# A change to a kernel

A Trainium2 kernel in raw Bass. Each change is traced through the code before it is run; then its result is given, and at the end why.

## The inputs

From the reference program:

~~~python
kernel_name = 'mk_metaformer_d1_conv_nchw768_r4_69ce9d'
~~~

The reference program's inputs, by name, type and shape:

~~~text
x: float32 [8, 192, 16, 16]
L0_conv_Wq: float32 [192, 192]
L0_conv_Wk: float32 [192, 192]
L0_conv_Wv: float32 [192, 192]
L0_conv_Wb: float32 [192, 12]
L0_conv_Wo: float32 [192, 192]
L0_ffn_router_w: float32 [192, 8]
L0_ffn_w_gate: float32 [8, 192, 192]
L0_ffn_w_up: float32 [8, 192, 192]
L0_ffn_w_down: float32 [8, 192, 192]
L0_ffn_ws_gate: float32 [192, 768]
L0_ffn_ws_up: float32 [192, 768]
L0_ffn_ws_down: float32 [768, 192]
L0_ffn_sg_w: float32 [192, 1]
L0_ffn_sg_b: float32 [1]
~~~

## The kernel

This version passes the check below. Parts that the changes do not touch are left out, as marked.

~~~python
import concourse.bass as bass
from concourse import mybir
from contextlib import ExitStack
F32, F32R = mybir.dt.float32, mybir.dt.float32r
ALU = mybir.AluOpType
ACT = mybir.ActivationFunctionType
X = mybir.AxisListType.X
NB, C, L = 8, 192, 256
NH, D = 12, 16
T = 16
NC = L // T
P = 128
C0, C1 = P, C - P
BP, BR, HP, HX = 4, 2, 6, 2
G = HP * D
E, H, HS = 8, 192, 768
UN = E + HS // H
HID = UN * H
KT = HID // P
GRP = [(0, 4), (4, 8), (8, 12), (12, 16), (16, 18)]
NG = len(GRP)
RING = 4
NQK, NVB = 2 * C, C + NH
EARLY = 14
FIRST = 4
LN_EXP = "natural_log_exp_and_others"
def build(nc, x, Wq, Wk, Wv, Wb, Wo, router_w, w_gate, w_up, w_down, ws_gate, ws_up, ws_down, sg_w, sg_b, out):
    ctx = ExitStack()
    with ctx:
        def sb(name, shape, dtype=F32):
            return ctx.enter_context(nc.sbuf_tensor(name, shape, dtype))
        place = {}
        def fixed(name, shape, dtype):
            place[name] = -(-nc.sbuf_base // 32) * 32, shape
            ctx.enter_context(nc.sbuf_tensor(name + "_area", shape, F32))
            return nc.alloc_sbuf_tensor_at(name, shape, dtype, offset=place[name][0])
        def view(name):
            return nc.alloc_sbuf_tensor_at(name + "_unsplit", place[name][1], F32, offset=place[name][0])
        def sem(name):
            return ctx.enter_context(nc.semaphore(name))
        kq_dram = nc.dram_tensor("kq_scratch", [NC, 2, BP, HX, BR, T, G], F32, kind="Internal").ap()
        Whi0 = sb("Whi0", [C0, UN, 2 * H], F32R)
        Wlo0, W1 = fixed("Wlo0", [P, UN, 2 * H], F32R), fixed("W1", [P, UN, 2 * H], F32R)
        raw0, raw1 = view("Wlo0"), view("W1")
        xT0 = sb("xT0", [C0, NB, L])
# ... lines 46 to 60 left out
        rstd_1 = sb("rstd_1", [P, 1])
        h = sb("h", [P, C])
        hT0, hT1 = sb("hT0", [C0, P]), sb("hT1", [C1, P])
        zc = sb("zc", [P, NH])
        qk = sb("qk", [P, 2, HX, HP, D])
        sq = sb("sq", [P, 2, HX, HP, D])
        v = sb("v", [P, HP, HX, D])
        ss, ez, lns, inv = sb("ss", [P, 24]), sb("ez", [P, NH]), sb("lns", [P, 36]), sb("inv", [P, 36])
        ksc = sb("ksc", [P, HX, HP])
        kqn = sb("kqn", [P, 2, HX, G])
        vn = sb("vn", [P, HP, HX, D])
        vT = sb("vT", [P, 2, HP, BR, T])
        KB = sb("KB", [P, BR, T, HP, D])
        QB = sb("QB", [P, BR, T, HP, D])
        Pr = sb("Pr", [P, BR, T, HP, D + 1])
        SH = sb("SH", [P, T, BR, HP, D])
        PQ = sb("PQ", [P, T // 2 * BR * HP, D])
        oT = sb("oT", [P, HP, BR, T])
        otok = sb("otok", [P, C])
        oc0, oc1 = sb("oc0", [C0, P]), sb("oc1", [C1, P])
        st2, mv2 = sb("st2", [P, 6]), sb("mv2", [P, 2])
        ve2, rstd2, nmr2 = sb("ve2", [P, 1]), sb("rstd2", [P, 1]), sb("nmr2", [P, 1])
        h2 = sb("h2", [P, C])
        h2T = sb("h2T", [P, 2 * P])
        hiT, loT = sb("hiT", [P, 2, 2 * P], F32R), sb("loT", [P, 2, 2 * P], F32R)
        negmax, prob = sb("negmax", [P, 1]), sb("prob", [P, E + 1])
        gt, eq, rank = sb("gt", [P, E, E]), sb("eq", [P, E, E]), sb("rank", [P, E])
        sel, den, rden, coef = sb("sel", [P, E]), sb("den", [P, 2]), sb("rden", [P, 2]), sb("coef", [P, 1])
        gate = sb("gate", [P, 2, UN])
        sg, ug = sb("sg", [P, RING, H]), sb("ug", [P, RING, H])
        hid = sb("hid", [P, HID // 2])
        hidT = sb("hidT", [P, 2, 4, P])
        res = sb("res", [P, C])
        bank = [ctx.enter_context(nc.psum_tensor(f"bank{i}", [P, 512], F32)) for i in range(8)]
        bA, bU, bDn = bank[0], bank[2], bank[3]
        bQK = bFa = bank[1]
        TT = bU[:, 0:2 * BR * G].rearrange("p (i b h d) -> p i b h d", i=2, b=BR, h=HP)
        u = bU[:, 2 * BR * G:2 * BR * (G + HP)].rearrange("p (i b h) -> p i b h", i=2, b=BR)
        bUp, bHt = bank[4:6], bank[6:8]
        s_whi, s_wlo0, s_w1, s_clear = (sem(n) for n in (
            "weights_hi_ready", "weights_lo0_ready", "weights_1_ready", "zeros_ready"))
        s_split = sem("tokens_split")
        s_wp, s_wo, s_wr, s_wd = (sem(n) for n in ("wp_in", "wo_in", "wr_in", "wd_in"))
        s_wu = [sem("up_weights0_in"), sem("up_weights1_in")]
        s_x = [sem("x_first_in"), sem("x_rest_in")]
        s_const, s_zero, s_id, s_low = sem("consts_ready"), sem("state_zero"), sem("ident_ready"), sem("lower_ready")
        s_sgb = sem("sgb_ready")
        s_chain = sem("dve_chain")
        s_pool = sem("pool_chain")
        s_act = sem("act_chain")
        s_xs, s_xT, s_st1, s_rs1, s_nm1, s_h, s_xh = (sem(n) for n in (
            "xs_ready", "xT_ready", "stats1_ready", "rstd1_ready", "nmr1_ready", "h_ready", "xh_ready"))
        s_hTp, s_hT, s_qk, s_vb, s_z, s_qks, s_vs, s_sq, s_ss, s_inv = (sem(n) for n in (
            "hT_psum_ready", "hT_ready", "qk_ready", "vb_ready", "z_ready", "qk_silu_ready", "v_silu_ready",
            "squares_ready", "norms_ready", "inv_ready"))
        s_kn, s_qn, s_vn, s_vT, s_place = (sem(n) for n in (
            "k_normed", "q_normed", "v_normed", "vT_ready", "v_placed"))
        s_scr = sem("scratch_written")
        s_KB, s_QB = [sem("KB_half0_in"), sem("KB_half1_in")], [sem("QB_half0_in"), sem("QB_half1_in")]
        s_state, s_pq, s_oT = sem("states_ready"), sem("states_read"), sem("o_summed")
        s_otok, s_ocp, s_oc, s_y, s_st2, s_rs2, s_nm2, s_h2 = (sem(n) for n in (
            "o_by_token", "oc_psum_ready", "oc_ready", "y_ready", "stats2_ready", "rstd2_ready", "nmr2_ready", "h2_ready"))
        s_h2Tp, s_h2T, s_lg, s_nmx, s_pr, s_gate = (sem(n) for n in (
            "h2T_psum_ready", "h2T_ready", "logits_ready", "negmax_ready", "probs_ready", "gates_ready"))
        s_up, s_ug, s_hid = sem("up_ready"), sem("unit_copied"), sem("hidden_ready")
        s_ht, s_htc, s_dg = sem("hidT_psum_ready"), sem("hidT_ready"), sem("down_group_done")
        s_rs_1, s_x1 = sem("one_plus_rstd1_ready"), sem("x1_ready")
        s_res, s_outp, s_outc, s_out = sem("res_ready"), sem("outT_psum_ready"), sem("out_copied"), sem("out_written")
        block = ctx.enter_context(nc.Block())
        def chunks(eng, step):
            def stages(c):
                return dict(X=c + 3, A=c + 2, A2=c + 1, R=c, Fa=c - 1, Fb=c - 2, Fc=c - 3)
            def edge(c):
                step(c, c % 2, {k: n for k, n in stages(c).items() if 0 <= n < NC})
            for c in range(-3, 4):
                edge(c)
            with eng.Fori(0, 4) as k:
                for j in range(2):
                    c = eng.snap(k * 2 + (4 + j))
                    step(c, j, stages(c))
            for c in range(12, NC + 3):
                edge(c)
        def old(w, n):
            return not isinstance(n, int) or n >= 0
        free = [b[:, i * 2 * H:(i + 1) * 2 * H] for b, n in (
            (hid[:, :], 3), (sg[:, :, :].rearrange("p r h -> p (r h)"), 2), (ug[:, :, :].rearrange("p r h -> p (r h)"), 2),
            (hidT[:, :, :, :].rearrange("p a k t -> p (a k t)"), 2)) for i in range(n)]
        def turn_bank(g):
            return g % 2
        @block.sync
        def _(sp):
            def scratch(a):
                sp.wait_ge(s_kn, a + 1)
                sp.wait_ge(s_qn, a + 1)
                for t in range(2):
                    for bp in range(BP):
                        sp.dma_start(kq_dram[bass.ds(a, 1), t, bp].rearrange("z x b i g -> (b i) (z x) g"),
                                     kqn[32 * bp:32 * bp + 32, t]).then_inc(s_scr, 16)
            def spread(a):
                sp.wait_ge(s_scr, (a + 1) * 128)
                for half in range(2):
                    lo, hi = half * (T // 2), (half + 1) * (T // 2)
                    for t, B, arrived, read, n in ((0, KB, s_KB, s_state, 1), (1, QB, s_QB, s_pq, 2)):
                        if old(0, a if not isinstance(a, int) else a - 1):
                            sp.wait_ge(read, a * (2 * n) - n + n * half)
                        for br in range(BR):
                            sp.dma_start(B[:, br, lo:hi].rearrange("p i h d -> p (i h d)"),
                                         kq_dram[bass.ds(a, 1), t, :, :, br, lo:hi].rearrange("z b x i g -> (z b x) (i g)")
                                         .unsqueeze(1).to_broadcast([BP * HX, D, T // 2 * G])).then_inc(arrived[half], 16)
            def load_x(i, lo, hi):
                sp.dma_start(xT0[:, :, lo:hi], x[:, 0:C0, lo:hi].rearrange("b c l -> c b l")).then_inc(s_x[i], 16)
                sp.dma_start(xT1[:, :, lo:hi], x[:, C0:C, lo:hi].rearrange("b c l -> c b l")).then_inc(s_x[i], 16)
            def load_up(i, to, lo, hi):
                for half, we, ws in ((0, w_gate, ws_gate), (H, w_up, ws_up)):
                    sp.dma_start(to[:, 0:E, half:half + H], we[:, lo:hi, :].rearrange("e c h -> c e h")).then_inc(s_wu[i], 16)
                    sp.dma_start(to[:, E:UN, half:half + H], ws[lo:hi, :].rearrange("c (s h) -> c s h", h=H)).then_inc(s_wu[i], 16)
            def store(lo, hi):
                sp.dma_start(out[:, 0:C0, lo:hi].rearrange("b c l -> c b l"), xT0[:, :, lo:hi]).then_inc(s_out, 16)
                sp.dma_start(out[:, C0:C, lo:hi].rearrange("b c l -> c b l"), xT1[:, :, lo:hi]).then_inc(s_out, 16)
            def load():
                load_x(0, 0, FIRST * T)
# ... lines 182 to 194 left out
            def load_later():
                load_x(1, FIRST * T, L)
                load_up(1, raw1[0:C1], C0, C)
                load_up(1, raw1[C1:P], C0, C)
                ke = E * H // P
                sp.dma_start(Wd[:, 0:ke, :], w_down.rearrange("e h c -> (e h) c").rearrange("(k p) c -> p k c", p=P)).then_inc(s_wd, 16)
                sp.dma_start(Wd[:, ke:KT, :], ws_down.rearrange("(k p) c -> p k c", p=P)).then_inc(s_wd, 16)
            def step(c, par, on):
                if "A2" in on:
                    scratch(on["A2"])
                    spread(on["A2"])
                if isinstance(c, int) and c == -1:
                    load_later()
                if isinstance(c, int) and on.get("Fc") == EARLY:
                    sp.wait_ge(s_outc, EARLY)
                    store(0, EARLY * T)
# ... lines 211 to 216 left out
        def _(pe):
            mm, tr = nc.tensor.matmul, nc.tensor.transpose
            def project(dst, a0, a1, w0, w1):
                mm(dst, a0, w0, start=True, stop=False)
                return mm(dst, a1, w1, start=False, stop=True)
            def turn(b, src):
                tr(b[:, 0:P], src[:, 0:C0], ident[:, :])
                return tr(b[0:C1, P:2 * P], src[:, C0:C], ident[:, :])
            def A_x(a):
                pe.wait_ge(s_xs, a + 1)
                if old(0, a if not isinstance(a, int) else a - 1):
                    pe.wait_ge(s_z, a)
                    pe.wait_ge(s_vs, a)
                tr(bA[:, 0:C0], xs0[:, :, :].rearrange("c b t -> c (b t)"), ident[:, :])
                tr(bA[:, C0:C], xs1.rearrange("c b t -> c (b t)"), ident[C1:P, C1:P]).then_inc(s_xT, 1)
            def A_h(a):
                pe.wait_ge(s_xh, a + 1)
                turn(bA, h).then_inc(s_hTp, 1)
            def A_proj(a, first=False):
                if first:
                    pe.wait_ge(s_wp, 8 * 16)
                pe.wait_ge(s_hT, a + 1)
                if old(0, a if not isinstance(a, int) else a - 4):
                    pe.wait_ge(s_nmx, a - 3)
                    pe.wait_ge(s_pr, a - 3)
                project(bQK[:, 0:NQK], hT0[:, :], hT1[:, :], Wp0[:, 0:NQK], Wp1[:, 0:NQK]).then_inc(s_qk, 1)
                project(bA[:, 0:NVB], hT0[:, :], hT1[:, :], Wp0[:, NQK:], Wp1[:, NQK:]).then_inc(s_vb, 1)
            def Fa_o(f):
                pe.wait_ge(s_otok, f + 1)
                pe.wait_ge(s_qks, f + 4 if not isinstance(f, int) else min(f + 4, NC))
                turn(bFa, otok).then_inc(s_ocp, 1)
            def Fa_y(f, first):
                if first:
                    pe.wait_ge(s_wo, 32)
                pe.wait_ge(s_oc, f + 1)
                mm(bFa[:, 0:C], ident[:, :], xh[:, bass.ds(f, 1), :].rearrange("p z c -> p (z c)"), start=True, stop=False)
                mm(bFa[:, 0:C], oc0[:, :], Wo0[:, :], start=False, stop=False)
                mm(bFa[:, 0:C], oc1[:, :], Wo1[:, :], start=False, stop=True).then_inc(s_y, 1)
            def Fa_h(f):
                pe.wait_ge(s_h2, f + 1)
                tr(bFa[:, 0:P], h2[:, 0:C0], ident[:, :])
                tr(bFa[0:C1, P:2 * P], h2[:, C0:C], ident[:, :])
                mm(bFa[C1:P, P:2 * P], h2[:, C0:C], ident[:, :], start=True, stop=True).then_inc(s_h2Tp, 1)
            def Fa_logits(f, first):
                if first:
                    pe.wait_ge(s_wr, 80)
                pe.wait_ge(s_h2T, f + 1)
                project(bFa[:, 0:E + 1], h2T[:, 0:P], h2T[0:C1, P:2 * P], Wr0[:, :], Wr1[:, :]).then_inc(s_lg, 1)
            def Fb_up(f, fp, n, first):
                if first and n == 0:
                    pe.wait_ge(s_wlo0, UN)
                    pe.wait_ge(s_w1, UN)
                if n == 0:
                    pe.wait_ge(s_split, f + 1)
                if n >= 2 or not isinstance(f, int) or f >= 1:
                    pe.wait_ge(s_ug, f * UN + (n - 1))
                to = bUp[n % 2][:, 0:2 * H]
                mm(to, hiT[:, fp, 0:P], Whi0[:, n], start=True, stop=False)
                mm(to, hiT[:, fp, 0:P], Wlo0[:, n], start=False, stop=False)
                mm(to, loT[:, fp, 0:P], Whi0[:, n], start=False, stop=False)
                mm(to, hiT[:, fp, P:2 * P], W1[:, n], start=False, stop=False)
                mm(to, loT[:, fp, P:2 * P], W1[:, n], start=False, stop=True).then_inc(s_up, 1)
            def Fb_turn(f, g):
                lo, hi = GRP[g]
                pe.wait_ge(s_hid, f * UN + -(-hi * P // H))
                if g >= 2:
                    pe.wait_ge(s_htc, f * NG + (g - 1))
                elif g == 0 and (not isinstance(f, int) or f >= 1):
                    pe.wait_ge(s_htc, f * NG)
                for k in range(lo, hi):
                    last = tr(bHt[turn_bank(g)][:, (k - lo) * P:(k - lo + 1) * P], hid[:, k % (KT // 2) * P:(k % (KT // 2) + 1) * P],
                              ident[:, :])
                last.then_inc(s_ht, 1)
            def Fb_down(f, fp, g, first):
                lo, hi = GRP[g]
                if first and g == 0:
                    pe.wait_ge(s_wd, 32)
                pe.wait_ge(s_htc, f * NG + (g + 1))
                if g == 0 and (not isinstance(f, int) or f >= 1):
                    pe.wait_ge(s_outc, f)
                if g == 0:
                    pe.wait_ge(s_x1, f + 1)
                    mm(bDn[:, 0:C], ident[:, :], xh[:, bass.ds(f, 1), :].rearrange("p z c -> p (z c)"), start=True, stop=False)
                for k in range(lo, hi):
                    last = mm(bDn[:, 0:C], hidT[:, turn_bank(g), k - lo, :], Wd[:, k, :], start=False, stop=(k == KT - 1))
                last.then_inc(s_dg, 1)
            def Fc_out(f):
                pe.wait_ge(s_res, f + 1)
                turn(bDn, res).then_inc(s_outp, 1)
            def step(c, par, on):
                X_, A, Fa, Fb, Fc = (on.get(k) for k in ("X", "A", "Fa", "Fb", "Fc"))
                first = isinstance(c, int)
                def do(n, fn, *args):
                    if n is not None:
                        fn(n, *args)
                def up(*ns):
                    for n in ns:
                        do(Fb, Fb_up, par, n, first and Fb == 0)
                def ht(g):
                    do(Fb, Fb_turn, g)
                def dn(g):
                    do(Fb, Fb_down, par, g, first and Fb == 0)
                do(A, A_h)
                do(Fc, Fc_out)
                up(0, 1)
                do(A, A_proj, first and A == 0)
                up(2, 3)
                do(Fa, Fa_o)
                up(4)
                do(Fa, Fa_y, first and Fa == 0)
                ht(0)
                up(5, 6)
                dn(0)
                do(Fa, Fa_h)
                ht(1)
                up(7)
                do(X_, A_x)
                do(Fa, Fa_logits, first and Fa == 0)
                up(8)
                dn(1)
                ht(2)
                up(9, 10, 11)
                ht(3)
                dn(2)
                ht(4)
                dn(3)
                dn(4)
            pe.wait_ge(s_id, 2)
            chunks(pe, step)
        @block.scalar
        def _(act):
            f = nc.scalar.activation
            n = [0]
            def chained(ins):
                n[0] += 1
                ins.then_inc(s_act, 1)
                act.wait_ge(s_act, n[0])
            def A_xs(a):
                if old(0, a if not isinstance(a, int) else a - 1):
                    act.wait_ge(s_xT, a)
                if isinstance(a, int) and a == FIRST:
                    act.wait_ge(s_x[1], 32)
                at = a * T
                f(xs0[:, :, :], xT0[:, :, bass.ds(at, T)], ACT.Copy)
                f(xs1, xT1[:, :, bass.ds(at, T)], ACT.Copy).then_inc(s_xs, 1)
            def A_h(a):
                act.wait_ge(s_nm1, a + 1)
                f(h[:, :], bA[:, 0:C], ACT.Identity, scale=rstd1[:, 0:1], bias=nmr1[:, 0:1]).then_inc(s_h, 1)
                act.wait_ge(s_rs_1, a + 1)
                f(xh[:, bass.ds(a, 1), :].rearrange("p z c -> p (z c)"), bA[:, 0:C], ACT.Identity, scale=rstd_1[:, 0:1],
                  bias=nmr1[:, 0:1]).then_inc(s_xh, 1)
            def A_hT(a):
                act.wait_ge(s_hTp, a + 1)
                f(hT0[:, :], bA[:, 0:P], ACT.Copy)
                f(hT1[:, :], bA[0:C1, P:2 * P], ACT.Copy).then_inc(s_hT, 1)
            def A_silu(a):
                act.wait_ge(s_qk, a + 1)
# ... lines 374 to 377 left out
                f(qk[:, 0], bQK[:, 0:C].rearrange("p (h x d) -> p x h d", h=HP, x=HX), ACT.Silu)
                f(qk[:, 1], bQK[:, C:2 * C].rearrange("p (h x d) -> p x h d", h=HP, x=HX), ACT.Silu).then_inc(s_qks, 1)
                act.wait_ge(s_vb, a + 1)
                act.wait_ge(s_z, a + 1)
                if old(0, a if not isinstance(a, int) else a - 1):
                    act.wait_ge(s_vn, a)
                f(v[:, :, :, :].rearrange("p h x d -> p (h x d)"), bA[:, 0:C], ACT.Silu).then_inc(s_vs, 1)
                act.wait_ge(s_qks, a + 1)
                f(sq[:, :, :, :, :].rearrange("p t x h d -> p (t x h d)"), qk[:, :, :, :, :].rearrange("p t x h d -> p (t x h d)"),
                  ACT.Square).then_inc(s_sq, 1)
            def A_inv(a):
# ... lines 389 to 396 left out
                if old(0, a if not isinstance(a, int) else a - 1):
                    act.wait_ge(s_kn, a)
                    act.wait_ge(s_qn, a)
                    act.wait_ge(s_vn, a)
                f(inv[:, :], lns[:, :], ACT.Exp, scale=-0.5).then_inc(s_inv, 1)
            def place(a, par, half):
                if half == 0:
                    act.wait_ge(s_vT, a + 1)
                if old(0, a if not isinstance(a, int) else a - 1):
                    act.wait_ge(s_state, a * 2 - 1 + half)
                lo = half * (T // 2)
                f(Pr[:, :, lo:lo + T // 2, :, D], vT[:, par, :, :, lo:lo + T // 2].rearrange("p h b i -> p b i h"),
                  ACT.Copy, scale=-1.0).then_inc(s_place, 1)
            def Fa_oc(q):
                act.wait_ge(s_ocp, q + 1)
                f(oc0[:, :], bFa[:, 0:P], ACT.Copy)
                f(oc1[:, :], bFa[0:C1, P:2 * P], ACT.Copy).then_inc(s_oc, 1)
            def Fa_x1(q):
                act.wait_ge(s_st2, q + 1)
                f(xh[:, bass.ds(q, 1), :].rearrange("p z c -> p (z c)"), bFa[:, 0:C], ACT.Copy).then_inc(s_x1, 1)
            def Fa_h(q):
                act.wait_ge(s_nm2, q + 1)
                if old(0, q if not isinstance(q, int) else q - 1):
                    act.wait_ge(s_h2Tp, q)
                f(h2[:, :], bFa[:, 0:C], ACT.Identity, scale=rstd2[:, 0:1],
                  bias=nmr2[:, 0:1]).then_inc(s_h2, 1)
            def Fa_hT(q, fp):
                act.wait_ge(s_h2Tp, q + 1)
                if old(0, q if not isinstance(q, int) else q - 1):
                    act.wait_ge(s_split, q)
                if old(0, q if not isinstance(q, int) else q - 2):
                    act.wait_ge(s_up, q * UN - UN)
                f(h2T[:, :], bFa[:, 0:2 * P], ACT.Copy)
                f(hiT[:, fp], bFa[:, 0:2 * P], ACT.Copy).then_inc(s_h2T, 1)
            def Fa_exp(q):
                act.wait_ge(s_nmx, q + 1)
                if old(0, q if not isinstance(q, int) else q - 1):
                    act.wait_ge(s_gate, q)
                f(prob[:, 0:E], bFa[:, 0:E], ACT.Exp, bias=negmax[:, 0:1])
                f(prob[:, E:E + 1], bFa[:, E:E + 1], ACT.Exp, scale=-1.0, bias=neg_sgb[:, 0:1]).then_inc(s_pr, 1)
            def weights_hi0(m):
                if m == 0:
                    act.wait_ge(s_wu[0], 4 * 16)
                f(Whi0[:, m], raw0[:, m], ACT.Copy).then_inc(s_whi, 1)
            def weights_hi1(m):
                if m == 0:
                    act.wait_ge(s_wu[1], 8 * 16)
                    act.wait_ge(s_clear, len(free))
                if m >= len(free):
                    act.wait_ge(s_w1, m - len(free) + 1)
                f(free[m % len(free)][C1:P].bitcast(F32R), raw1[C1:P, m], ACT.Copy).then_inc(s_whi, 1)
            def unit(q, fp, m):
                act.wait_ge(s_up, q * UN + (m + 1))
                if m >= RING or not isinstance(q, int) or q >= 1:
                    act.wait_ge(s_hid, q * UN + (m + 1 - RING))
                if m == 0:
                    act.wait_ge(s_gate, q + 1)
                f(sg[:, m % RING], bUp[m % 2][:, 0:H], ACT.Silu)
                f(ug[:, m % RING], bUp[m % 2][:, H:2 * H], ACT.Copy, scale=gate[:, fp, m:m + 1]).then_inc(s_ug, 1)
            def hidden(q, g):
                lo, hi = GRP[g]
                act.wait_ge(s_ht, q * NG + (g + 1))
                if g >= 2:
                    act.wait_ge(s_dg, q * NG + (g - 1))
                elif g == 0 and (not isinstance(q, int) or q >= 1):
                    act.wait_ge(s_dg, q * NG)
                w = (hi - lo) * P
                f(hidT[:, turn_bank(g)].rearrange("p k t -> p (k t)")[:, 0:w], bHt[turn_bank(g)][:, 0:w], ACT.Copy).then_inc(s_htc, 1)
            def Fc_res(q):
                act.wait_ge(s_dg, q * NG + NG)
                if old(0, q if not isinstance(q, int) else q - 1):
                    act.wait_ge(s_outp, q)
                f(res[:, :], bDn[:, 0:C], ACT.Copy).then_inc(s_res, 1)
            def Fc_out(q):
                act.wait_ge(s_outp, q + 1)
                at = q * T
                f(xT0[:, :, bass.ds(at, T)], bDn[:, 0:P].rearrange("c (b t) -> c b t", b=NB), ACT.Copy)
                f(xT1[:, :, bass.ds(at, T)], bDn[0:C1, P:2 * P].rearrange("c (b t) -> c b t", b=NB), ACT.Copy).then_inc(s_outc, 1)
            def step(c, par, on):
                X_, A, A2, R, Fa, Fb, Fc = (on.get(k) for k in ("X", "A", "A2", "R", "Fa", "Fb", "Fc"))
                if n[0]:
                    act.sem_clear(s_act)
                    n[0] = 0
                def do(q, fn, *args):
                    if q is not None:
                        fn(q, *args)
                def units(*ms):
                    for m in ms:
                        do(Fb, unit, par, m)
                        if isinstance(c, int) and c == 1:
                            weights_hi1(m)
                def hT(g):
                    do(Fb, hidden, g)
                do(A, A_h)
                do(Fc, Fc_res)
                do(R, place, par, 1)
                units(0)
                do(A, A_hT)
                units(1)
                do(A, A_silu)
                units(2)
                do(X_, A_xs)
                do(Fa, Fa_oc)
                units(3)
                do(Fc, Fc_out)
                units(4)
                hT(0)
                units(5)
                do(Fa, Fa_x1)
                units(6)
                do(Fa, Fa_h)
                do(A2, place, 1 - par, 0)
                do(Fa, Fa_hT, 1 - par)
                hT(1)
                units(7)
                do(A, A_inv)
                if isinstance(c, int) and Fa == 0:
                    act.wait_ge(s_sgb, 1)
                do(Fa, Fa_exp)
                units(8)
                hT(2)
                units(9, 10, 11)
                hT(3)
                hT(4)
                if isinstance(c, int) and c == -1:
                    for m in range(UN):
                        weights_hi0(m)
# ... lines 524 to 528 left out
        def _(pool):
            tt = nc.gpsimd.tensor_tensor
            n = [0]
            def chained(ins):
                n[0] += 1
                ins.then_inc(s_pool, 1)
                pool.wait_ge(s_pool, n[0])
            def rstd(a, ready, mv, ve, out_, eps, done, used):
                pool.wait_ge(ready, a + 1)
                if old(0, a if not isinstance(a, int) else a - 1):
                    pool.wait_ge(used, a)
                chained(tt(ve[:, :], mv[:, 1:2], eps[:, :], ALU.add))
                tt(out_[:, :], ve[:, :], neg_half[:, :], ALU.pow).then_inc(done, 1)
            def A_rstd(a):
                rstd(a, s_st1, mv1, ve1, rstd1, eps6, s_rs1, s_h)
                pool.wait_ge(s_rs1, a + 1)
                if old(0, a if not isinstance(a, int) else a - 1):
                    pool.wait_ge(s_xh, a)
                tt(rstd_1[:, :], rstd1[:, :], one[:, :], ALU.add).then_inc(s_rs_1, 1)
            def A_norm(a):
                pool.wait_ge(s_inv, a + 1)
                if old(0, a if not isinstance(a, int) else a - 1):
                    pool.wait_ge(s_scr, a * 128)
                    pool.wait_ge(s_vT, a)
                tt(kqn[:, 1].rearrange("p x (h d) -> p (x h) d", d=D), qk[:, 0].rearrange("p x h d -> p (x h) d"),
                   inv[:, 0:12].unsqueeze(2).to_broadcast([P, NH, D]), ALU.mult).then_inc(s_qn, 1)
                pool.wait_ge(s_vs, a + 1)
                tt(vn[:, :, :, :].rearrange("p h x d -> p (h x) d"), v[:, :, :, :].rearrange("p h x d -> p (h x) d"),
                   inv[:, 24:36].unsqueeze(2).to_broadcast([P, NH, D]), ALU.mult).then_inc(s_vn, 1)
            def products(c, half, part):
                if part == 0:
# ... lines 560 to 565 left out
                tt(PQ[:, at * BR * HP:(at + n) * BR * HP].rearrange("p (i b h) d -> p i b (h d)", i=n, b=BR),
                   SH[:, lo:lo + n].rearrange("p i b h d -> p i b (h d)"),
                   QB[:, :, lo:lo + n].rearrange("p b i h d -> p i b (h d)"), ALU.mult).then_inc(s_pq, 1)
                if part == 1:
                    pool.wait_ge(s_pq, c * 4 + (2 * half + 2))
            def sums(c, half, w):
                chained(tt(PQ[:, :, 0:w], PQ[:, :, 0:w], PQ[:, :, w:2 * w], ALU.add))
            def rest(c, half):
                lo = half * (T // 2)
                sums(c, half, 4)
                sums(c, half, 2)
                if half == 0 and old(0, c if not isinstance(c, int) else c - 1):
                    pool.wait_ge(s_otok, c)
                s = PQ[:, :, 0:2].rearrange("p (i b h) d -> p i b h d", i=T // 2, b=BR)
                tt(oT[:, :, :, lo:lo + T // 2].rearrange("p h b i -> p i b h"), s[:, :, :, :, 0], s[:, :, :, :, 1],
                   ALU.add).then_inc(s_oT, 1)
            def weights_lo0(m):
                pool.wait_ge(s_whi, m + 1)
                tt(Wlo0[:, m], raw0[:, m], Whi0[:, m].bitcast(F32), ALU.subtract).then_inc(s_wlo0, 1)
            def weights_1(m):
                pool.wait_ge(s_whi, UN + m + 1)
                tt(W1[:, m], raw1[:, m], free[m % len(free)], ALU.subtract).then_inc(s_w1, 1)
            def split(q, fp):
                pool.wait_ge(s_h2T, q + 1)
                tt(loT[:, fp], h2T[:, :], hiT[:, fp].bitcast(F32), ALU.subtract).then_inc(s_split, 1)
            def hidden(q, m):
                pool.wait_ge(s_ug, q * UN + (m + 1))
                if m >= UN // 2 or not isinstance(q, int) or q >= 1:
                    last = ((m - UN // 2) % UN + 1) * H - 1
                    g = [lo * P <= last < hi * P for lo, hi in GRP].index(True)
                    pool.wait_ge(s_ht, q * NG + (g + 1 - (0 if m >= UN // 2 else NG)))
                r = m % (UN // 2)
                tt(hid[:, r * H:(r + 1) * H], sg[:, m % RING], ug[:, m % RING], ALU.mult).then_inc(s_hid, 1)
            def step(c, par, on):
                X_, A2, R, Fa, Fb = (on.get(k) for k in ("X", "A2", "R", "Fa", "Fb"))
                Fo = None if isinstance(c, int) and c == NC else Fa
                if n[0]:
                    pool.sem_clear(s_pool)
                    n[0] = 0
                def do(q, fn, *args):
                    if q is not None:
                        fn(q, *args)
                def units(*ms):
                    for m in ms:
                        do(Fb, hidden, m)
                        if isinstance(c, int) and c == 1:
                            weights_1(m)
                do(A2, A_norm)
                do(Fo, products, 1, 0)
                do(Fo, products, 1, 1)
                do(Fo, sums, 1, 8)
                do(Fo, rest, 1)
                units(0, 1, 2, 3, 4)
                do(Fa, rstd, s_st2, mv2, ve2, rstd2, eps5, s_rs2, s_h2)
                units(5)
                do(R, products, 0, 0)
                do(R, products, 0, 1)
                do(Fa, split, 1 - par)
                units(6, 7)
                do(R, sums, 0, 8)
                do(X_, A_rstd)
                units(8, 9, 10)
                do(R, rest, 0)
                units(11)
                if isinstance(c, int) and c == -1:
                    for m in range(UN):
                        weights_lo0(m)
# ... lines 633 to 648 left out
        def _(dve):
            tt, ts = nc.vector.tensor_tensor, nc.vector.tensor_scalar
            n = [0]
            def count(ins):
                n[0] += 1
                ins.then_inc(s_chain, 1)
                return s_chain, n[0]
            def stats(src, st, mv, done):
                dve.wait_ge(*count(nc.vector.bn_stats(st[:, :], src)))
                nc.vector.bn_aggr(mv[:, :], st[:, :]).then_inc(done, 1)
            def A_stats(a):
                dve.wait_ge(s_xT, a + 1)
                if old(0, a if not isinstance(a, int) else a - 1):
                    dve.wait_ge(s_rs1, a)
                    dve.wait_ge(s_nm1, a)
                stats(bA[:, 0:C], st1, mv1, s_st1)
            def nmr(a, mv, rs, out_, rs_ready, used, done):
                dve.wait_ge(rs_ready, a + 1)
                if old(0, a if not isinstance(a, int) else a - 1):
                    dve.wait_ge(used, a)
                nc.vector.scalar_tensor_tensor(out=out_[:, :], in0=mv[:, 0:1], scalar=-1.0, in1=rs[:, :], op0=ALU.mult,
                                               op1=ALU.mult).then_inc(done, 1)
            def A_z(a):
                dve.wait_ge(s_vb, a + 1)
                if old(0, a if not isinstance(a, int) else a - 1):
                    dve.wait_ge(s_inv, a)
                ts(zc[:, :], bA[:, C:C + NH], -40.0, None, ALU.max).then_inc(s_z, 1)
            def A_ss(a):
                dve.wait_ge(s_sq, a + 1)
                if old(0, a if not isinstance(a, int) else a - 1):
                    dve.wait_ge(s_inv, a)
                nc.vector.tensor_reduce(ss[:, :], sq[:, :, :, :, :].rearrange("p t x h d -> p (t x h) d"), X, ALU.add).then_inc(s_ss, 1)
            def A_kn(a):
                dve.wait_ge(s_inv, a + 1)
                if old(0, a if not isinstance(a, int) else a - 1):
                    dve.wait_ge(s_scr, a * 128)
                w = count(tt(ksc[:, :, :], inv[:, 12:24].rearrange("p (x h) -> p x h", x=HX),
                             inv[:, 24:36].rearrange("p (h x) -> p x h", x=HX), ALU.mult))
                dve.wait_ge(*w)
                tt(kqn[:, 0].rearrange("p x (h d) -> p (x h) d", d=D), qk[:, 1].rearrange("p x h d -> p (x h) d"),
                   ksc[:, :, :].rearrange("p x h -> p (x h)").unsqueeze(2).to_broadcast([P, NH, D]), ALU.mult).then_inc(s_kn, 1)
            def A_vT(a, par):
                dve.wait_ge(s_vn, a + 1)
                if old(0, a if not isinstance(a, int) else a - 2):
                    dve.wait_ge(s_place, a * 2 - 2)
                nc.vector.transpose(vT[:, par].rearrange("p h b i -> p (h b i)"), vn[:, :, :, :].rearrange("p h x d -> p (h x d)")).then_inc(s_vT, 1)
            def Fa_otok(q):
                dve.wait_ge(s_oT, q * 2 + 2)
                if old(0, q if not isinstance(q, int) else q - 1):
                    dve.wait_ge(s_ocp, q)
                nc.vector.transpose(otok[:, :], oT[:, :, :, :].rearrange("p h b i -> p (h b i)")).then_inc(s_otok, 1)
            def last_out():
                dve.wait_ge(s_QB[1], NC * 32)
                dve.wait_ge(s_oT, 2 * NC - 1)
                w = count(tt(PQ[:, :, :].rearrange("p (i b h) d -> p i b (h d)", i=T // 2, b=BR),
                             SH[:, T // 2:T].rearrange("p i b h d -> p i b (h d)"),
                             QB[:, :, T // 2:T].rearrange("p b i h d -> p i b (h d)"), ALU.mult))
                for n in (8, 4, 2):
                    dve.wait_ge(*w)
                    w = count(tt(PQ[:, :, 0:n], PQ[:, :, 0:n], PQ[:, :, n:2 * n], ALU.add))
                dve.wait_ge(*w)
                two = PQ[:, :, 0:2].rearrange("p (i b h) d -> p i b h d", i=T // 2, b=BR)
                tt(oT[:, :, :, T // 2:T].rearrange("p h b i -> p i b h"), two[:, :, :, :, 0], two[:, :, :, :, 1],
                   ALU.add).then_inc(s_oT, 1)
            def Fa_stats(q):
                dve.wait_ge(s_y, q + 1)
                if old(0, q if not isinstance(q, int) else q - 1):
                    dve.wait_ge(s_rs2, q)
                    dve.wait_ge(s_nm2, q)
                stats(bFa[:, 0:C], st2, mv2, s_st2)
            def Fa_max(q):
                dve.wait_ge(s_lg, q + 1)
                nc.vector.tensor_reduce(negmax[:, :], bFa[:, 0:E], X, ALU.max, negate=True).then_inc(s_nmx, 1)
            def Fa_gates(q, fp):
                pe_, po = prob[:, 0:E].unsqueeze(2).to_broadcast([P, E, E]), prob[:, 0:E].unsqueeze(1).to_broadcast([P, E, E])
                w = {}
                def rank1():
                    dve.wait_ge(s_pr, q + 1)
                    if old(0, q if not isinstance(q, int) else q - 2):
                        dve.wait_ge(s_ug, q * UN - UN)
                    w["dif"] = count(tt(gt[:, :, :], po, pe_, ALU.subtract))
                    count(ts(den[:, 1:2], prob[:, E:E + 1], 1.0, None, ALU.add))
                def rank2():
                    dve.wait_ge(*w["dif"])
                    w["eq"] = count(nc.vector.scalar_tensor_tensor(out=eq[:, :, :], in0=gt[:, :, :], scalar=0.0, in1=lower[:, :, :],
                                                                   op0=ALU.is_equal, op1=ALU.mult))
                def rank3():
                    dve.wait_ge(*w["eq"])
                    w["gt"] = count(nc.vector.scalar_tensor_tensor(out=gt[:, :, :], in0=gt[:, :, :], scalar=0.0, in1=eq[:, :, :],
                                                                   op0=ALU.is_gt, op1=ALU.add))
                def rank4():
                    dve.wait_ge(*w["gt"])
                    w["rank"] = count(nc.vector.tensor_reduce(rank[:, :], gt[:, :, :], X, ALU.add))
                def pick():
                    dve.wait_ge(*w["rank"])
                    w["sel"] = count(nc.vector.scalar_tensor_tensor(out=sel[:, :], in0=rank[:, :], scalar=2.0, in1=prob[:, 0:E],
                                                                    op0=ALU.is_lt, op1=ALU.mult))
                def total():
                    dve.wait_ge(*w["sel"])
                    w["den"] = count(nc.vector.tensor_reduce(den[:, 0:1], sel[:, :], X, ALU.add))
                def recip():
                    dve.wait_ge(*w["den"])
                    w["rden"] = count(nc.vector.reciprocal(rden[:, :], den[:, :]))
                def coefs():
                    dve.wait_ge(*w["rden"])
                    w["om"] = count(ts(coef[:, :], rden[:, 1:2], -1.0, 1.0, ALU.mult, ALU.add))
                    count(ts(gate[:, fp, E:UN], one[:, 0:1].to_broadcast([P, UN - E]), rden[:, 1:2], None, ALU.mult))
                def coef2():
                    dve.wait_ge(*w["om"])
                    w["co"] = count(tt(coef[:, :], coef[:, :], rden[:, 0:1], ALU.mult))
                def last():
                    dve.wait_ge(*w["co"])
                    ts(gate[:, fp, 0:E], sel[:, :], coef[:, 0:1], None, ALU.mult).then_inc(s_gate, 1)
                return [rank1, rank2, rank3, rank4, pick, total, recip, coefs, coef2, last]
            def negate_sgb():
                dve.wait_ge(s_wr, 80)
                ts(neg_sgb[:, :], sgb[:, :], -1.0, None, ALU.mult).then_inc(s_sgb, 1)
            def step(c, par, on):
                X_, A, A2, R, Fa, Fb, Fc = (on.get(k) for k in ("X", "A", "A2", "R", "Fa", "Fb", "Fc"))
                gates = Fa_gates(Fa, 1 - par) if Fa is not None else []
                def others(done):
                    def after(n, q, fn, *args):
                        if done == n and q is not None:
                            fn(q, *args)
                    if done == 0 and isinstance(c, int) and c == NC:
                        last_out()
                    after(16, A2, A_kn)
                    after(22, A2, A_vT, 1 - par)
                    after(24, A, A_z)
                    after(26, Fa, Fa_otok)
                    after(34, Fa, Fa_stats)
                    after(39, Fa, nmr, mv2, rstd2, nmr2, s_rs2, s_h2, s_nm2)
                    after(41, A, A_ss)
                    after(48, X_, A_stats)
                    after(50, Fa, Fa_max)
                    if 0 <= done - 54 < len(gates):
                        gates[done - 54]()
                    if done == 63 and isinstance(c, int) and c == 0:
                        negate_sgb()
                    after(64, X_, nmr, mv1, rstd1, nmr1, s_rs1, s_xh, s_nm1)
                if R is None:
                    for k in range(4 * T):
                        others(k)
                if R is not None:
# ... lines 793 to 801 left out
                        def each(fn, waits):
                            got = []
                            for br in range(BR):
                                if waits[br] is not None:
                                    dve.wait_ge(*waits[br])
                                got.append(fn(br))
                            return got
# ... lines 809 to 815 left out
                        def grow(br):
                            ins = tt(SH[:, i, br], prev[:, br], TT[:, i % 2, br], ALU.add)
                            if i % (T // 2) == T // 2 - 1 and br == BR - 1:
                                ins.then_inc(s_state, 1)
                                return s_state, c * 2 + (i // (T // 2) + 1)
                            return count(ins)
# ... lines 822 to 835 left out
_INS = ['x', 'L0_conv_Wq', 'L0_conv_Wk', 'L0_conv_Wv', 'L0_conv_Wb', 'L0_conv_Wo', 'L0_ffn_router_w', 'L0_ffn_w_gate',
        'L0_ffn_w_up', 'L0_ffn_w_down', 'L0_ffn_ws_gate', 'L0_ffn_ws_up', 'L0_ffn_ws_down', 'L0_ffn_sg_w', 'L0_ffn_sg_b']
def kernel(**inputs):
# ... lines 839 to 844 left out
    for name in _INS:
# ... lines 846 to 849 left out
        args.append(nc.dram_tensor(f"in_{name}_dram", a.shape, _mybir.dt.from_np(a.dtype), kind="ExternalInput").ap())
    o = nc.dram_tensor("out_0_dram", (NB, C, L), _mybir.dt.float32, kind="ExternalOutput").ap()
# ... lines 852 to 855 left out
~~~

## The check

Each version is built for the chip and then run in the instruction-level simulator with its race detector on. The run must end, and the outputs must be finite and agree with the reference within bounds. A version can fail by a data race, a semaphore race, a deadlock, NaN or inf, wrong values, a read of memory that it has not written, or a refusal by the build. The simulator fills memory that was never written with NaN and refuses most reads of bytes that still belong to an earlier tile.

## Change 1, to the kernel above

~~~diff
--- before.py
+++ after.py
@@ -23,6 +23,7 @@
 NQK, NVB = 2 * C, C + NH
 EARLY = 14
 FIRST = 4
+HIDDEN_AT = (5, 9, 20, 27, 30, 33, 38, 44, 52, 55, 58, 61)
 LN_EXP = "natural_log_exp_and_others"
 def build(nc, x, Wq, Wk, Wv, Wb, Wo, router_w, w_gate, w_up, w_down, ws_gate, ws_up, ws_down, sg_w, sg_b, out):
     ctx = ExitStack()
@@ -73,6 +74,8 @@
         KB = sb("KB", [P, BR, T, HP, D])
         QB = sb("QB", [P, BR, T, HP, D])
         Pr = sb("Pr", [P, BR, T, HP, D + 1])
+        u = sb("u", [P, 2, BR, HP])
+        TT = sb("TT", [P, 2, BR, HP, D])
         SH = sb("SH", [P, T, BR, HP, D])
         PQ = sb("PQ", [P, T // 2 * BR * HP, D])
         oT = sb("oT", [P, HP, BR, T])
@@ -87,16 +90,14 @@
         gt, eq, rank = sb("gt", [P, E, E]), sb("eq", [P, E, E]), sb("rank", [P, E])
         sel, den, rden, coef = sb("sel", [P, E]), sb("den", [P, 2]), sb("rden", [P, 2]), sb("coef", [P, 1])
         gate = sb("gate", [P, 2, UN])
-        sg, ug = sb("sg", [P, RING, H]), sb("ug", [P, RING, H])
+        sg = sb("sg", [P, RING, H])
         hid = sb("hid", [P, HID // 2])
         hidT = sb("hidT", [P, 2, 4, P])
         res = sb("res", [P, C])
         bank = [ctx.enter_context(nc.psum_tensor(f"bank{i}", [P, 512], F32)) for i in range(8)]
-        bA, bU, bDn = bank[0], bank[2], bank[3]
+        bA, bDn = bank[0], bank[2]
         bQK = bFa = bank[1]
-        TT = bU[:, 0:2 * BR * G].rearrange("p (i b h d) -> p i b h d", i=2, b=BR, h=HP)
-        u = bU[:, 2 * BR * G:2 * BR * (G + HP)].rearrange("p (i b h) -> p i b h", i=2, b=BR)
-        bUp, bHt = bank[4:6], bank[6:8]
+        bUp, bHt = bank[3:6], bank[6:8]
         s_whi, s_wlo0, s_w1, s_clear = (sem(n) for n in (
             "weights_hi_ready", "weights_lo0_ready", "weights_1_ready", "zeros_ready"))
         s_split = sem("tokens_split")
@@ -122,7 +123,7 @@
             "o_by_token", "oc_psum_ready", "oc_ready", "y_ready", "stats2_ready", "rstd2_ready", "nmr2_ready", "h2_ready"))
         s_h2Tp, s_h2T, s_lg, s_nmx, s_pr, s_gate = (sem(n) for n in (
             "h2T_psum_ready", "h2T_ready", "logits_ready", "negmax_ready", "probs_ready", "gates_ready"))
-        s_up, s_ug, s_hid = sem("up_ready"), sem("unit_copied"), sem("hidden_ready")
+        s_up, s_sg, s_hid = sem("up_ready"), sem("unit_silu_ready"), sem("hidden_ready")
         s_ht, s_htc, s_dg = sem("hidT_psum_ready"), sem("hidT_ready"), sem("down_group_done")
         s_rs_1, s_x1 = sem("one_plus_rstd1_ready"), sem("x1_ready")
         s_res, s_outp, s_outc, s_out = sem("res_ready"), sem("outT_psum_ready"), sem("out_copied"), sem("out_written")
@@ -143,7 +144,7 @@
         def old(w, n):
             return not isinstance(n, int) or n >= 0
         free = [b[:, i * 2 * H:(i + 1) * 2 * H] for b, n in (
-            (hid[:, :], 3), (sg[:, :, :].rearrange("p r h -> p (r h)"), 2), (ug[:, :, :].rearrange("p r h -> p (r h)"), 2),
+            (hid[:, :], 3), (sg[:, :, :].rearrange("p r h -> p (r h)"), 2),
             (hidT[:, :, :, :].rearrange("p a k t -> p (a k t)"), 2)) for i in range(n)]
         def turn_bank(g):
             return g % 2
@@ -268,9 +269,9 @@
                     pe.wait_ge(s_w1, UN)
                 if n == 0:
                     pe.wait_ge(s_split, f + 1)
-                if n >= 2 or not isinstance(f, int) or f >= 1:
-                    pe.wait_ge(s_ug, f * UN + (n - 1))
-                to = bUp[n % 2][:, 0:2 * H]
+                if n >= 3 or not isinstance(f, int) or f >= 1:
+                    pe.wait_ge(s_hid, f * UN + (n - 2))
+                to = bUp[n % 3][:, 0:2 * H]
                 mm(to, hiT[:, fp, 0:P], Whi0[:, n], start=True, stop=False)
                 mm(to, hiT[:, fp, 0:P], Wlo0[:, n], start=False, stop=False)
                 mm(to, loT[:, fp, 0:P], Whi0[:, n], start=False, stop=False)
@@ -449,10 +450,7 @@
                 act.wait_ge(s_up, q * UN + (m + 1))
                 if m >= RING or not isinstance(q, int) or q >= 1:
                     act.wait_ge(s_hid, q * UN + (m + 1 - RING))
-                if m == 0:
-                    act.wait_ge(s_gate, q + 1)
-                f(sg[:, m % RING], bUp[m % 2][:, 0:H], ACT.Silu)
-                f(ug[:, m % RING], bUp[m % 2][:, H:2 * H], ACT.Copy, scale=gate[:, fp, m:m + 1]).then_inc(s_ug, 1)
+                f(sg[:, m % RING], bUp[m % 3][:, 0:H], ACT.Silu).then_inc(s_sg, 1)
             def hidden(q, g):
                 lo, hi = GRP[g]
                 act.wait_ge(s_ht, q * NG + (g + 1))
@@ -588,14 +586,6 @@
             def split(q, fp):
                 pool.wait_ge(s_h2T, q + 1)
                 tt(loT[:, fp], h2T[:, :], hiT[:, fp].bitcast(F32), ALU.subtract).then_inc(s_split, 1)
-            def hidden(q, m):
-                pool.wait_ge(s_ug, q * UN + (m + 1))
-                if m >= UN // 2 or not isinstance(q, int) or q >= 1:
-                    last = ((m - UN // 2) % UN + 1) * H - 1
-                    g = [lo * P <= last < hi * P for lo, hi in GRP].index(True)
-                    pool.wait_ge(s_ht, q * NG + (g + 1 - (0 if m >= UN // 2 else NG)))
-                r = m % (UN // 2)
-                tt(hid[:, r * H:(r + 1) * H], sg[:, m % RING], ug[:, m % RING], ALU.mult).then_inc(s_hid, 1)
             def step(c, par, on):
                 X_, A2, R, Fa, Fb = (on.get(k) for k in ("X", "A2", "R", "Fa", "Fb"))
                 Fo = None if isinstance(c, int) and c == NC else Fa
@@ -607,7 +597,6 @@
                         fn(q, *args)
                 def units(*ms):
                     for m in ms:
-                        do(Fb, hidden, m)
                         if isinstance(c, int) and c == 1:
                             weights_1(m)
                 do(A2, A_norm)
@@ -725,7 +714,7 @@
                 def rank1():
                     dve.wait_ge(s_pr, q + 1)
                     if old(0, q if not isinstance(q, int) else q - 2):
-                        dve.wait_ge(s_ug, q * UN - UN)
+                        dve.wait_ge(s_hid, q * UN - UN)
                     w["dif"] = count(tt(gt[:, :, :], po, pe_, ALU.subtract))
                     count(ts(den[:, 1:2], prob[:, E:E + 1], 1.0, None, ALU.add))
                 def rank2():
@@ -760,6 +749,17 @@
                     dve.wait_ge(*w["co"])
                     ts(gate[:, fp, 0:E], sel[:, :], coef[:, 0:1], None, ALU.mult).then_inc(s_gate, 1)
                 return [rank1, rank2, rank3, rank4, pick, total, recip, coefs, coef2, last]
+            def hidden(q, fp, m):
+                if m == 0:
+                    dve.wait_ge(s_gate, q + 1)
+                dve.wait_ge(s_sg, q * UN + (m + 1))
+                if m >= UN // 2 or not isinstance(q, int) or q >= 1:
+                    last = ((m - UN // 2) % UN + 1) * H - 1
+                    g = [lo * P <= last < hi * P for lo, hi in GRP].index(True)
+                    dve.wait_ge(s_ht, q * NG + (g + 1 - (0 if m >= UN // 2 else NG)))
+                r = m % (UN // 2)
+                nc.vector.scalar_tensor_tensor(out=hid[:, r * H:(r + 1) * H], in0=bUp[m % 3][:, H:2 * H], scalar=gate[:, fp, m:m + 1],
+                                               in1=sg[:, m % RING], op0=ALU.mult, op1=ALU.mult).then_inc(s_hid, 1)
             def negate_sgb():
                 dve.wait_ge(s_wr, 80)
                 ts(neg_sgb[:, :], sgb[:, :], -1.0, None, ALU.mult).then_inc(s_sgb, 1)
@@ -772,9 +772,11 @@
                             fn(q, *args)
                     if done == 0 and isinstance(c, int) and c == NC:
                         last_out()
+                    if done in HIDDEN_AT:
+                        after(done, Fb, hidden, par, HIDDEN_AT.index(done))
                     after(16, A2, A_kn)
                     after(22, A2, A_vT, 1 - par)
-                    after(24, A, A_z)
+                    after(14, A, A_z)
                     after(26, Fa, Fa_otok)
                     after(34, Fa, Fa_stats)
                     after(39, Fa, nmr, mv2, rstd2, nmr2, s_rs2, s_h2, s_nm2)
~~~

### Trace

1. The diff, hunk by hunk.
- `HIDDEN_AT`: 12 positions in the Vector loop.
- `u`, `TT`: moved from PSUM bank 2 to new SBUF tensors.
- `ug` dropped; `bDn` moves from bank 3 to bank 2; `bUp` grows to banks 3 to 5; `bHt` stays on 6 and 7.
- `s_ug` is replaced by `s_sg`; `free` loses its two `ug` entries.
- `Fb_up`: waits on `s_hid`, bank `n % 3`.
- `unit`: only the Silu, incrementing `s_sg`; the `s_gate` wait is gone.
- `hidden`: leaves Pool and becomes a Vector `scalar_tensor_tensor`.
- `rank1`: waits on `s_hid`.
- `A_z`: moves from 24 to 14.

2. New tensors. `TT` holds 2·2·6·16 = 384 fp32, 1536 B, and `u` 24 fp32, 96 B. `ug` was 4·192·4 = 3072 B. The use shrinks by 1440 B. The shapes equal the old views ([P,2,2,6,16] and [P,2,2,6]). The printed reader `prev[:, br], TT[:, i % 2, br]` indexes the same way. The writers of `TT` and `u` are left out. The old names pointed at one Vector-only bank, so no other engine gains an access.

3. Does the shorter `free` still serve the weight split? `hid` has 1152 columns = 3·384, `sg` 768 = 2·384, `hidT` 1024, which holds 2·384. That is seven slots. Slot reuse: `weights_hi1(7)` waits `s_w1 >= 7 - 7 + 1 = 1`, which is `weights_1(0)`, the reader of slot 0. m = 11 waits for 5, the reader of slot 4. Pool runs `units(0, 1, 2, 3, 4)` before its `rstd` for `Fa`, and those need only `s_whi` up to 12+5, which the Scalar engine reaches at `units(4)`. No cycle. The clearing loop is left out; the printed wait uses `len(free)`.

4. Can the first live units overwrite slots Pool still reads? `Fb` = 0 starts at c = 2. `up(0)` waits `s_w1 >= UN`, so `s_up` = 1 follows all `weights_1`. `unit` waits for `s_up`, Vector `hidden` waits for `s_sg`, and `hidT` is written after `s_ht`. All three buffers are behind that wait.

5. PSUM ring of three. Unit n uses bank n%3, and 12 is divisible by 3, so the pattern carries between chunks. For f = 0, n = 3 waits `s_hid >= 1`: unit 0 consumed. n = 11 waits 9: unit 8. For f = 5, n = 0 waits 58 = 4·12+10: unit 9 of chunk 4, the last user of ring bank 0. The Vector read follows `dve.wait_ge(s_sg, ...)`, so `s_hid` also covers the Scalar read. The Trainium skill's page on PSUM says two engines on one bank and quadrant collide even on disjoint columns and even when both read. Silu reads columns 0:192 and Vector 192:384 of one bank, but Vector waits for `s_sg` of that unit. The next Silu on that bank needs the matmul that waits for the Vector read. The two accesses are ordered both ways.

6. `sg` ring. `unit` m waits `s_hid >= q*12 + m - 3`, the completion of unit m−4. m = 4 gives 1, and q = 5, m = 0 gives 57 = unit 8 of chunk 4, slot 0. Correct.

7. Operands of the new instruction: one PSUM input, `sg` in SBUF, a [P,1] fp32 scalar from `gate`, fp32 output in SBUF, all starting at partition 0. One PSUM tensor input is legal, and the quadrants agree. The product (up·gate)·silu has the same rounding order as before.

8. Is the same-engine read of `gate` fenced? The page on VectorE warns that a scalar operand just written is stale without a semaphore. `hidden` at m = 0 waits `s_gate >= q + 1`. `last` issues after `co`, whose chain count is above the count of the `gate[:, fp, E:UN]` write, so both parts are complete. Parity: gates for `Fa` = c−1 use `1 - par`, and `hidden` for `Fb` = c−2 uses `par`; next step the same chunk sees the flipped parity. `rank1` for q waits 12q−12, all of chunk q−2, issued in the previous Vector step.

9. `hid` reuse. m = 6: last = 191, group 0, `s_ht >= 5q+1`. m = 8: 575, block 4, group 1. m = 11: 1151, block 8, group 2. m = 0 with q ≥ 1: 1343, block 10, group 2, giving 5q−2. Same ranges as the removed Pool code.

10. Deadlock by in-order Vector placement, a middle step. Hidden 0 at 5 and 1 at 9 need `up(0,1)`, `A_h`, `A_hT` and `place`, whose Vector inputs come from the previous step. Hidden 2 at 20 needs `unit` 2, behind `A_silu`, which waits `s_z`. Would 24 have blocked it? Yes, but `after(14, A, A_z)` comes first. `A_silu` also waits `s_vn` at a, given by this step's first Pool item, `A_norm`, with inputs from earlier steps. If the unseen waits of `A_silu` include `s_kn`, position 16 supplies it. `A_z` itself needs `A_proj`, which follows only `up(1)` and `s_hT`.

11. Hidden 3 at 27 needs `Fa_oc`, then `Fa_o`, then `s_otok`, issued at 26. Hidden 4 at 30: `up(4)` needs `s_hid` 2 of this chunk. Hidden 5 at 33 sits behind `hT(0)`; `ht(0)` needs ceil(512/192) = 3 units, done at 20. Hidden 6 at 38 sits behind `Fa_x1`, needing `s_st2` from 34. Hidden 7 at 44 sits behind `Fa_h` (39), `Fa_hT` and `hT(1)`; `ht(1)` needs 6 units, done at 33. `place(A2, 0)` needs `s_state` 2c+1, the first half of the states. The increment is at i = 7, about position 31.

12. Hidden 8 at 52 sits behind `A_inv` (`A_ss` at 41) and `Fa_exp` (`Fa_max` at 50). Hidden 9 at 55 sits behind `hT(2)`; `ht(2)` needs ceil(1536/192) = 8, done at 52 or earlier (hidden 7 at 44). `up(11)` needs 9, hidden 8. `ht(3)` needs 11 and `ht(4)` 12, both on PE after `up(11)`, with no Vector item of this step behind them. The order closes.

13. Ends. At c = 2, `Fb` = 0 skips early waits by the integer guards. At c = 17, `Fb` = 15 and R is None, so `for k in range(4*T)` meets all 12 positions up to 61. With R on, the calls to `others` are partly left out; positions of every remainder mod 4 were already in use (16, 41, 26, 39).

14. Waits that left with removed blocks. Pool loses `s_ug` and `s_ht`. Its `split` overwrites `loT` for q−2, covered through `s_h2T` by the Scalar wait `act.wait_ge(s_up, q * UN - UN)`. `rstd` keeps its `used` waits, `A_norm` keeps `s_scr` and `s_vT`, and `rest` keeps `s_otok`. The Scalar engine's lost `s_gate` guarded only the gate read that moved, and `Fa_exp` has its own. PE's `bDn`, `bA` and `bFa` writes keep `s_outc`, `s_z`/`s_vs`, and `s_nmx`/`s_pr`.

15. `A_z` earlier reads `bA` at 14. The Scalar read of `bA` for v waits `s_z`, and `s_hT` precedes `A_proj`, so no two readers meet. `zc` reuse waits `s_inv` at a.

16. Weighing: no fault found. The riskiest new access is Vector's read of `bUp[m % 3]` beside the Silu on the same bank, closed by `dve.wait_ge(s_sg, q * UN + (m + 1))` and by `Fb_up`'s `s_hid` wait. The residual risk is the unseen calls of `others` and the unseen clear of `free`. The forecast is a pass.

Verdict before the run: it passes the check (chance of passing: 87 in 100).

### Result

The version passed the check. It also gave the right result on a Trainium2 chip.

## Why change 1 passed

A near version deadlocked:

~~~text
DeadlockException: Deadlock detected!
simulate(): machine quiescent with 13 timeline(s) still parked — deadlock:
  Core 0: DVE waits for ACT, ACT waits for PE, PE waits for DVE.
  The program has branches, so an instruction said to be still to come may never run.
  Core 0: DVE is stuck at I-4924 (TensorScalarPtr, kernel.py:761): unit_silu_ready (Sem166) is 3 and must be >= 4. ACT I-2409 (Activation, kernel.py:453) would add 1, but comes 2 instructions after I-2406, where ACT is stuck; 116 more instructions would add to it.
[cut]
~~~

From that version to this one:

~~~diff
--- before.py
+++ after.py
@@ -24,5 +24,5 @@
 EARLY = 14
 FIRST = 4
-HIDDEN_AT = (5, 9, 20, 24, 29, 33, 38, 44, 52, 55, 58, 61)
+HIDDEN_AT = (5, 9, 20, 27, 30, 33, 38, 44, 52, 55, 58, 61)
 LN_EXP = "natural_log_exp_and_others"
 def build(nc, x, Wq, Wk, Wv, Wb, Wo, router_w, w_gate, w_up, w_down, ws_gate, ws_up, ws_down, sg_w, sg_b, out):
~~~

The fragile place is the Vector queue, which now runs `hidden` at fixed positions. `hidden` waits with `dve.wait_ge(s_sg, q * UN + (m + 1))`. On the Scalar engine `units(3)` comes after `do(Fa, Fa_oc)`, which waits for `s_ocp`. PE raises `s_ocp` in `Fa_o` only after `pe.wait_ge(s_otok, f + 1)`, and the Vector engine raises `s_otok` in `after(26, Fa, Fa_otok)`. So unit 3 must be consumed after position 26. The 27 in `HIDDEN_AT` does this.

The near version has 24 there. The message shows DVE waiting for `unit_silu_ready` to reach 4 while it is 3. That is unit 3 of chunk 0, at c = 2. ACT is stuck at I-2406, before I-2409, which would add the missing 1. The message prints the cycle DVE, ACT, PE. It does not name what ACT and PE wait for; likely these are `s_ocp` and `s_otok`. The near version also has 29 in place of 30, but unit 3 stops it first.

`A_z` at 14 serves the same rule for unit 2 at 20, because `A_silu` waits for `s_z`. The old 24 with unit 2 at 20 was not run.

The rule comes from the code: each engine waits in program order, so a Vector wait must follow every Vector item its producer needs. The message confirms it.

The trace in hindsight. The forecast was right. Step 11 decided it: hidden 3 at 27 needs `Fa_oc`, `Fa_o` and `s_otok` from 26. Step 10 applied the same test to `A_z`.

Step 10 is false where it says "which follows only `up(1)` and `s_hT`". `A_proj` also waits for `s_nmx` and `s_pr` at a − 3 once a is 4 or more. With a = c + 2 that is c − 1, given by chunk c − 2 in the previous step, so the order still closes.

Steps 2, 3, 10 and 13 met left-out lines: the writers of `TT` and `u`, the clearing of `free`, part of `A_silu`, and the calls of `others`. The passing run shows no failure from any of them, on the simulator or the chip.

To carry over. When work moves onto another engine's in-order queue at fixed positions, check for each wait that every item of that same queue which its producer needs, through the other engines, is issued at an earlier position.
